# A change to a kernel

A Trainium2 kernel in Tile for eight cores. Each change is traced through the code before it is run; then its result is given, and at the end why.

## The inputs

From the reference program:

~~~python
kernel_name = 'mk_flamingo_gated_d1_seqx_r8_480754'
~~~

The reference program's inputs, by name, type and shape, before any split over the cores:

~~~text
x: bfloat16 [2, 256, 128]
ctx_1024: bfloat16 [2, 512, 128]
g_xattn: bfloat16 [1]
g_ffn: bfloat16 [1]
L0_xattn_Wq1: bfloat16 [128, 512]
L0_xattn_Wk1: bfloat16 [128, 512]
L0_xattn_Wv1: bfloat16 [128, 512]
L0_xattn_Wk2: bfloat16 [128, 512]
L0_xattn_Wv2: bfloat16 [128, 512]
L0_xattn_Wo: bfloat16 [512, 128]
L0_xattn_bo: bfloat16 [128]
L0_ffn_gate_w: bfloat16 [128, 8]
L0_ffn_gate_b: bfloat16 [8]
L0_ffn_w1: bfloat16 [8, 128, 512]
L0_ffn_b1: bfloat16 [8, 512]
L0_ffn_w2: bfloat16 [8, 512, 128]
L0_ffn_b2: bfloat16 [8, 128]
L0_ffn_ws1: bfloat16 [128, 512]
L0_ffn_bs1: bfloat16 [512]
L0_ffn_ws2: bfloat16 [512, 128]
L0_ffn_bs2: bfloat16 [128]
~~~

## The kernel

This version passes the check below.

~~~python
import concourse.bass as bass
import concourse.tile as tile
from concourse import mybir
from concourse.libnrt import ArmIdentity
from concourse.kernels.custom_comms.operand import DstId, get_peer_info, remote_transfer
F32 = mybir.dt.float32
BF16 = mybir.dt.bfloat16
ALU = mybir.AluOpType
ACTF = mybir.ActivationFunctionType
AX = mybir.AxisListType
NARM = 256
PA_OF = {}
for _k in range(NARM):
    _a = ArmIdentity(_k, n=NARM)
    PA_OF[_k // 128, _a.logical] = _a.pa
def half_mask(mask, t):
    bits = [k for k in range(16) if mask >> k & 1]
    return sum(1 << k for k in bits[t::2])
def input_shard_spec():
    return {"x": ("core_a", None, None), "ctx_1024": ("core_a", None, None)}
def kernel(tc, ins, outs):
    nc = tc.nc
    out = outs[0]
    x, ctx = ins["x"], ins["ctx_1024"]
    W = lambda n: ins["L0_xattn_" + n]
    Fw = lambda n: ins["L0_ffn_" + n]
    with tc.sbuf_pool(name="sb", bufs=1) as sb, tc.psum_pool(name="ps", bufs=1) as ps, tc.manual_schedule():
        cnt = [0]
        def T(shape, dt, name):
            cnt[0] += 1
            return sb.tile(shape, dt, name=f"{name}_{cnt[0]}")
        def P(k, shape, dt=F32):
            cnt[0] += 1
            return ps.tile(shape, dt, name=f"p{cnt[0]}", tag=f"b{k}")
        xk = T([128, 2, 128], BF16, "xk")
        cx = T([128, 4, 128], BF16, "cx")
        wq = T([128, 512], BF16, "wq")
        wk1 = T([128, 512], BF16, "wk1")
        wk2 = T([128, 512], BF16, "wk2")
        wv1 = T([128, 512], BF16, "wv1")
        wv2 = T([128, 512], BF16, "wv2")
        wo = T([128, 4, 128], BF16, "wo")
        xr = T([64, 128], BF16, "xr")
        gg = T([128, 2], BF16, "gg")
        bo = T([64, 128], BF16, "bo")
        gw = T([128, 8], BF16, "gw")
        gb = T([128, 8], BF16, "gb")
        b1 = T([128, 512], BF16, "b1")
        b2 = T([128, 128], BF16, "b2")
        w1 = T([128, 9, 512], BF16, "w1")
        w2 = T([128, 9, 4, 128], BF16, "w2")
        nc.sync.dma_start(out=xk[:], in_=x[0, :, :].rearrange("(p t) d -> p t d", t=2))
        nc.scalar.dma_start(out=wk1[:], in_=W("Wk1")[:, :])
        nc.sync.dma_start(out=wk2[:], in_=W("Wk2")[:, :])
        nc.scalar.dma_start(out=cx[:], in_=ctx[0, :, :].rearrange("(p t) d -> p t d", t=4))
        nc.sync.dma_start(out=wq[:], in_=W("Wq1")[:, :])
        nc.sync.dma_start(out=wv1[:], in_=W("Wv1")[:, :])
        nc.sync.dma_start(out=wv2[:], in_=W("Wv2")[:, :])
        nc.sync.dma_start(out=bo[:], in_=W("bo")[:].partition_broadcast(64))
        nc.sync.dma_start(out=wo[:], in_=W("Wo")[:, :].rearrange("(i p) d -> p i d", p=128))
        nc.sync.dma_start(out=w1[:, 0:8, :], in_=Fw("w1")[:, :, :].rearrange("e d h -> d e h"))
        nc.sync.dma_start(out=w1[:, 8, :], in_=Fw("ws1")[:, :])
        zz = T([128, 128], BF16, "zz")
        nc.gpsimd.memset(zz[:], 0.0)
        ident = T([128, 128], BF16, "ident")
        nc.gpsimd.memset(ident[:], 0.0)
        nc.gpsimd.affine_select(out=ident[:], in_=ident[:], compare_op=ALU.not_equal, fill=1.0,
                                base=0, pattern=[[-1, 128]], channel_multiplier=1)
        junk = T([128, 1], F32, "junk")
        nc.scalar.preload_act_table_set("natural_log_exp_and_others")
        qz = T([128, 4, 2, 64], BF16, "qz")
        for hh in range(2):
            nc.vector.memset(qz[64 * (1 - hh):64 * (2 - hh), :, hh, :], 0.0)
        eps = T([128, 1], F32, "eps")
        nc.vector.memset(eps[:], 1e-5)
        onec = T([128, 1], BF16, "onec")
        nc.vector.memset(onec[:], 1.0)
        wvz = T([128, 2, 2, 4, 2, 64], BF16, "wvz")
        xrbc = T([128, 128], F32, "xrbc")
        zT = T([128, 128], BF16, "zT")
        comb = T([128, 128], BF16, "comb")
        combT = T([128, 128], BF16, "combT")
        nc.vector.memset(xrbc[64:128, :], 0.0)
        nc.vector.memset(zT[:, 64:128], 0.0)
        nc.vector.memset(combT[:, 64:128], 0.0)
        nc.vector.memset(comb[:], 0.0)
        onef = T([128, 128], F32, "onef")
        nc.vector.memset(onef[:], 1.0)
        blk = T([128, 128], BF16, "blk")
        nc.vector.memset(blk[:], 0.0)
        nc.vector.memset(blk[0:64, 0:64], 1.0)
        nc.vector.memset(blk[64:128, 64:128], 1.0)
        O = T([128, 4, 128], BF16, "O")
        nc.vector.memset(O[:, :, 64:128], 0.0)
        id2 = T([128, 64], F32, "id2")
        id2t = T([128, 64], F32, "id2t")
        IND = T([128, 9, 64], BF16, "IND")
        nc.vector.tensor_copy(out=IND[:, 0, :], in_=ident[:, 8:9].to_broadcast([128, 64]))
        nc.vector.tensor_copy(out=IND[:, 1:9, :], in_=ident[:, 0:8].unsqueeze(2).to_broadcast([128, 8, 64]))
        nc.vector.tensor_tensor(out=id2[:], in0=ident[:, 0:64], in1=ident[:, 64:128], op=ALU.add)
        jv = nc.vector.partition_id() % 4
        nc.gpsimd.dma_start(out=gg[:, 0:1], in_=ins["g_xattn"][:].partition_broadcast(128))
        nc.gpsimd.dma_start(out=gg[:, 1:2], in_=ins["g_ffn"][:].partition_broadcast(128))
        pw = P(4, [128, 512])
        def warm(n, cols=512):
            for _ in range(n):
                nc.tensor.matmul(pw[:, 0:cols], lhsT=zz[:], rhs=zz[:, 0:1].to_broadcast([128, cols]), start=True, stop=True)
        def tpe(k, src, n):
            p = P(k, [128, n, 128], BF16)
            for i in range(n):
                nc.tensor.transpose(p[:, i, :], src(i), ident[:])
            return p
        warm(6)
        st = T([128, 2, 6], F32, "st")
        mv = T([128, 2, 2], F32, "mv")
        rs = T([128, 2], F32, "rs")
        lv = T([128, 2], F32, "lv")
        xn = T([128, 2, 128], BF16, "xn")
        for t in range(2):
            nc.vector.bn_stats(out=st[:, t, :], in_=xk[:, t, :])
        for t in range(2):
            nc.vector.bn_aggr(out=mv[:, t, :], in_=st[:, t, :])
        nc.scalar.activation(out=lv[:], in_=mv[:, :, 1], func=ACTF.Ln, bias=eps[:])
        nc.scalar.activation(out=rs[:], in_=lv[:], func=ACTF.Exp, scale=-0.5)
        for t in range(2):
            nc.vector.tensor_scalar(out=xn[:, t, :], in0=xk[:, t, :], scalar1=mv[:, t, 0:1], scalar2=rs[:, t:t + 1],
                                    op0=ALU.subtract, op1=ALU.mult)
        jg = nc.gpsimd.partition_id() % 4
        nc.gpsimd.dma_start(out=xr[:], in_=x[0, bass.ds(jg * 64, 64), :].rearrange("(u t) d -> t u d", t=2))
        nc.gpsimd.memset(gb[:], 0.0)
        nc.gpsimd.memset(b2[:], 0.0)
        nc.gpsimd.memset(b1[:], 0.0)
        for hh in range(2):
            for s in range(2):
                nc.gpsimd.memset(wvz[:, s, hh, :, 1 - hh, :], 0.0)
        nc.sync.dma_start(out=b1[0:8, :], in_=Fw("b1")[:, :])
        nc.sync.dma_start(out=b1[8:9, :], in_=Fw("bs1")[:].unsqueeze(0))
        nc.sync.dma_start(out=gw[:], in_=Fw("gate_w")[:, :])
        nc.sync.dma_start(out=gb[0:1, :], in_=Fw("gate_b")[:].unsqueeze(0))
        nc.sync.dma_start(out=w2[:, 8, :, :], in_=Fw("ws2")[:, :].rearrange("(p c) d -> p c d", c=4))
        nc.sync.dma_start(out=w2[:, 0:8, :, :], in_=Fw("w2")[:, :, :].rearrange("e (p c) d -> p e c d", c=4))
        nc.sync.dma_start(out=b2[0:8, :], in_=Fw("b2")[:, :])
        nc.sync.dma_start(out=b2[8:9, :], in_=Fw("bs2")[:].unsqueeze(0))
        for s, wv in enumerate((wv1, wv2)):
            for hh in range(2):
                nc.gpsimd.tensor_copy(out=wvz[:, s, hh, :, hh, :], in_=wv[:].rearrange("p (i h d) -> p i h d", i=4, h=2)[:, :, hh, :])
        cxT = T([128, 4, 128], BF16, "cxT")
        xnT = T([128, 2, 128], BF16, "xnT")
        Q = T([128, 2, 512], BF16, "Q")
        eg = T([128, 2], F32, "eg")
        tgf = T([128, 2], F32, "tgf")
        tg, tf = tgf[:, 0:1], tgf[:, 1:2]
        tfh = T([128, 1], F32, "tfh")
        xrb = T([64, 128], F32, "xrb")
        keysT = [xnT[:, 0, :], xnT[:, 1, :]] + [cxT[:, t, :] for t in range(4)]
        keysN = [xn[:, 0, :], xn[:, 1, :]] + [cx[:, t, :] for t in range(4)]
        GR = ((0, 2), (2, 1), (3, 1))
        pe = [T([128, 6, 128], BF16, f"pe{i}") for i in range(4)]
        X = [T([128, 2, 128], BF16, f"X{i}") for i in range(4)]
        rc = T([128, 4], F32, "rc")
        dg = T([128, 4, 64], BF16, "dg")
        rl = T([128, 4, 64], F32, "rl")
        pX, pO, pL, pB, pSs, pR = {}, {}, {}, {}, {}, {}
        dgm = T([128, 4, 128], BF16, "dgm")
        safe = [False]
        units = [(0, (0, 1)), (0, (2, 3, 4, 5)), (1, (0, 1)), (1, (2, 3, 4, 5)), (2, (0, 1)), (2, (2, 3, 4, 5)), (3, (0, 1, 2)), (3, (3, 4, 5))]
        GI = (0, 0, 1, 2)
        def smm(k):
            i, cs = units[k]
            pS = P((3, 0, 1, 4, 2, 3, 0, 1)[k], [128, len(cs), 128])
            for z, c in enumerate(cs):
                nc.tensor.matmul(pS[:, z, :], lhsT=keysT[c], rhs=Q[:, 0 if c < 2 else 1, i * 128:(i + 1) * 128],
                                 start=z == 0, stop=False if safe[0] else z == len(cs) - 1)
                if safe[0]:
                    nc.tensor.matmul(pS[:, z, :], lhsT=allo[:], rhs=dgm[:, i, :], start=False, stop=z == len(cs) - 1)
            nc.scalar.activation(out=pe[i][:, cs[0]:cs[-1] + 1, :], in_=pS[:], func=ACTF.Exp)
        xqT = T([128, 2, 32], BF16, "xqT")
        wkT = [T([128, 4, 128], BF16, f"wkT{s}") for s in range(2)]
        half = lambda hh: slice(64 * hh, 64 * hh + 64)
        p1 = tpe(0, lambda i: wk1[:, i * 128:(i + 1) * 128], 4)
        p2 = tpe(1, lambda i: wk2[:, i * 128:(i + 1) * 128], 4)
        p3a = tpe(2, lambda i: cx[:, i, :], 2)
        p4 = tpe(3, lambda i: xn[:, i, :], 2)
        nc.scalar.copy(out=wkT[0][:], in_=p1[:])
        nc.scalar.copy(out=wkT[1][:], in_=p2[:])
        nc.scalar.activation(out=eg[:], in_=gg[:], func=ACTF.Exp, scale=-2.0)
        nc.vector.tensor_copy(out=cxT[:, 0:2, :], in_=p3a[:])
        nc.vector.tensor_copy(out=xqT[:], in_=p4[:, :, bass.ds(jv * 32, 32)])
        nc.vector.tensor_copy(out=xnT[:], in_=p4[:])
        p3b = tpe(6, lambda i: cx[:, 2 + i, :], 2)
        nc.scalar.copy(out=cxT[:, 2:4, :], in_=p3b[:])
        nc.vector.tensor_scalar(out=eg[:], in0=eg[:], scalar1=1.0, scalar2=None, op0=ALU.add)
        IS = ((0,), (1,), (2, 3))
        def qmm(b):
            js = IS[b]
            pq = []
            for hh in range(2):
                p = P(((5, 0), (4, 1), (7, 2))[b][hh], [128, len(js), 64])
                for z, i in enumerate(js):
                    nc.tensor.matmul(p[:, z, :], lhsT=wq[:, i * 128:(i + 1) * 128], rhs=xqT[:].rearrange("p t u -> p (t u)"),
                                     start=True, stop=True)
                pq.append(p)
            isl = slice(js[0], js[-1] + 1)
            nc.scalar.activation(out=qz[half(1), isl, 1, :], in_=pq[1][half(1), :, :], func=ACTF.Copy, scale=0.125)
            return lambda: nc.vector.tensor_scalar(out=qz[half(0), isl, 0, :], in0=pq[0][half(0), :, :], scalar1=0.125, scalar2=None, op0=ALU.mult)
        qcopies = {}
        def q2mm(b):
            js = IS[b]
            for s in range(2):
                pQ = P(((5, 0), (4, 1), (2, 3))[b][s], [128, len(js), 2, 64])
                for z, i in enumerate(js):
                    nc.tensor.matmul(pQ[:, z, :, :], lhsT=wkT[s][:, i, :], rhs=qz[:, i, :, :], start=True, stop=True)
                qcopies[b, s] = lambda s=s, pQ=pQ: (nc.vector.tensor_copy if s == 0 or b == 2 else nc.scalar.copy)(
                    out=Q[:, s, 128 * js[0]:128 * js[-1] + 128], in_=pQ[:].rearrange("p i h n -> p (i h n)"))
                if b < 2:
                    qcopies[b, s]()
        qmm(0)()
        nc.vector.reciprocal(out=eg[:], in_=eg[:])
        qmm(1)()
        q3 = qmm(2)
        nc.vector.tensor_scalar(out=tgf[:], in0=eg[:], scalar1=2.0, scalar2=-1.0, op0=ALU.mult, op1=ALU.add)
        q2mm(0); q2mm(1)
        nc.vector.tensor_scalar(out=tfh[:], in0=tf, scalar1=0.5, scalar2=None, op0=ALU.mult)
        nc.vector.tensor_copy(out=comb[:, 8:9], in_=tf)
        q3()
        smm(0); smm(1); smm(2); smm(3)
        q2mm(2)
        qcopies[2, 0]()
        xrb0 = T([64, 128], F32, "xrb0")
        nc.gpsimd.tensor_scalar(out=xrb0[:], in0=bo[:], scalar1=tg[0:64, :], scalar2=None, op0=ALU.mult)
        nc.gpsimd.tensor_tensor(out=xrb[:], in0=xrb0[:], in1=xr[:], op=ALU.add)
        nc.gpsimd.tensor_scalar(out=id2t[:], in0=id2[:], scalar1=tg, scalar2=None, op0=ALU.mult)
        ws = [T([128, 4, 64 >> k], F32, f"ws{k}") for k in range(7)]
        for k in range(7):
            src = wo if k == 0 else ws[k - 1]
            nc.gpsimd.tensor_tensor(out=ws[k][:], in0=src[:, :, 0:64 >> k], in1=src[:, :, 64 >> k:128 >> k], op=ALU.add)
        wm = T([128, 4], BF16, "wm")
        nc.gpsimd.tensor_scalar(out=wm[:], in0=ws[6][:, :, 0], scalar1=-1.0 / 128, scalar2=None, op0=ALU.mult)
        allo = T([128, 128], BF16, "allo")
        nc.gpsimd.memset(allo[:], 1.0)
        iot = T([128, 8], F32, "iot")
        nc.gpsimd.iota(iot[:], pattern=[[1, 8]], base=0, channel_multiplier=0, allow_small_or_imprecise_dtypes=True)
        M = [T([128, 3, 64], BF16, f"M{u}") for u in range(6)]
        for u in range(6):
            nc.gpsimd.memset(M[u][:, (2 if 0 < u < 4 else 1):3, :], 0.0)
        every = T([32, 8, 2, 128], BF16, "every")
        nc.gpsimd.memset(every[:], 0.0)
        str_ = T([64, 6], F32, "str")
        mvr = T([64, 2], F32, "mvr")
        cl = T([128, 4], F32, "cl")
        def check():
            nc.vector.tensor_scalar(out=cl[:], in0=rc[:], scalar1=1e-15, scalar2=1e15, op0=ALU.max, op1=ALU.min)
            nc.vector.tensor_tensor(out=cl[:], in0=cl[:], in1=rc[:], op=ALU.is_equal)
        def checksum():
            p = P(1, [128, 4])
            nc.tensor.matmul(p[:], lhsT=onef[:], rhs=cl[:], start=True, stop=True)
            with nc.allow_low_precision(reason="integer counts up to 512 are exact"):
                nc.vector.tensor_reduce(out=flag[:], in_=p[0:1, :], axis=AX.X, op=ALU.add)
        def lmm(k):
            i, cs = units[k]
            g = GI[i]
            i0, n = GR[g]
            if i == i0 and cs[0] == 0:
                pL[g] = P((5, 5, 4)[g], [128, n])
            for c in cs:
                nc.tensor.matmul(pL[g][:, i - i0:i - i0 + 1], lhsT=pe[i][:, c, :], rhs=onec[:],
                                 start=c == 0 and i == i0, stop=c == 5 and i == i0 + n - 1)
        def xmm(k):
            i, cs = units[k]
            for c in cs:
                if c in (0, 2):
                    pX[i, c // 2] = P({(3, 2): 0, (2, 2): 2}.get((i, c), (7, 6)[c // 2]), [128, 128])
                nc.tensor.matmul(pX[i, 0 if c < 2 else 1][:], lhsT=keysN[c], rhs=pe[i][:, c, :],
                                 start=c in (0, 2), stop=c in (1, 5))
        def xcopy(i, s, eng):
            (nc.scalar.copy if eng == "a" else nc.vector.tensor_copy)(out=X[i][:, s, :], in_=pX[i, s][:])
        def recip(g):
            i0, n = GR[g]
            nc.vector.reciprocal(out=rc[:, i0:i0 + n], in_=pL[g][:])
        def diag(g):
            i0, n = GR[g]
            nc.vector.tensor_tensor(out=dg[:, i0:i0 + n, :], in0=id2t[:].unsqueeze(1).to_broadcast([128, n, 64]),
                                    in1=rc[:, i0:i0 + n].unsqueeze(2).to_broadcast([128, n, 64]), op=ALU.mult)
        def bmm(g):
            i0, n = GR[g]
            pB[g] = P((3, 5, 4)[g], [128, n, 64])
            nc.tensor.matmul(pB[g][:], lhsT=blk[:], rhs=dg[:, i0:i0 + n, :], start=True, stop=True)
        def rlcopy(g, eng):
            i0, n = GR[g]
            (nc.scalar.copy if eng == "a" else nc.vector.tensor_copy)(out=rl[:, i0:i0 + n, :], in_=pB[g][:])
        def omm(g):
            i0, n = GR[g]
            pO[g] = P((2, 6, 1)[g], [128, n, 64])
            for s in range(2):
                for ii in range(n):
                    for hh in range(2):
                        nc.tensor.matmul(pO[g][:, ii, :], lhsT=wvz[:, s, hh, i0 + ii, :, :].rearrange("p h d -> p (h d)"),
                                         rhs=X[i0 + ii][:, s, hh * 64:(hh + 1) * 64],
                                         start=s == 0 and ii == 0 and hh == 0, stop=s == 1 and ii == n - 1 and hh == 1)
        def onorm(g):
            i0, n = GR[g]
            nc.vector.tensor_tensor(out=O[:, i0:i0 + n, 0:64], in0=pO[g][:], in1=rl[:, i0:i0 + n, :], op=ALU.mult)
        def rtmm(g):
            i0, n = GR[g]
            if g == 0:
                pR[1] = P(5, [128, 64])
                nc.tensor.matmul(pR[1][:], lhsT=xrbc[:], rhs=id2[:], start=True, stop=False)
            for i in range(i0, i0 + n):
                nc.tensor.matmul(pR[1][:], lhsT=wm[:, i:i + 1].to_broadcast([128, 128]), rhs=O[:, i, 0:64], start=False, stop=False)
                nc.tensor.matmul(pR[1][:], lhsT=wo[:, i, :], rhs=O[:, i, 0:64], start=False, stop=i == 3)
        def rmm(g):
            i0, n = GR[g]
            if g == 0:
                pR[0] = P(7, [128, 128])
            for i in range(i0, i0 + n):
                nc.tensor.matmul(pR[0][:], lhsT=O[:, i, :], rhs=wo[:, i, :], start=i == 0, stop=i == 3)
        y = T([64, 128], BF16, "y")
        flag = T([1, 1], mybir.dt.int32, "flag")
        pwd = {}
        def warm(n, cols=512):
            for _ in range(n):
                nc.tensor.matmul(pwd[0][:, 0:cols], lhsT=zz[:], rhs=zz[:, 0:1].to_broadcast([128, cols]), start=True, stop=True)
        def run():
            if safe[0]:
                nc.scalar.preload_act_table_set("natural_log_exp_and_others")
            if safe[0]:
                smm(0); smm(1); smm(2); smm(3)
            lmm(0); xmm(0); xcopy(0, 0, "v")
            if not safe[0]:
                qcopies[2, 1]()
            smm(4)
            lmm(1); xmm(1); xcopy(0, 1, "v")
            smm(5); lmm(2); xmm(2); xcopy(1, 0, "v")
            if not safe[0]:
                nc.vector.bn_stats(out=str_[:], in_=xrb[:])
            smm(6); lmm(3); recip(0); xmm(3); xcopy(1, 1, "v"); diag(0)
            if not safe[0]:
                nc.vector.bn_aggr(out=mvr[:], in_=str_[:])
            smm(7); lmm(4); xmm(4); xcopy(2, 0, "v")
            lmm(5); recip(1); xmm(5); xcopy(2, 1, "a"); diag(1)
            bmm(0); rlcopy(0, "a")
            if not safe[0]:
                nc.vector.tensor_scalar(out=xrbc[0:64, :], in0=xrb[:], scalar1=mvr[:, 0:1], scalar2=None, op0=ALU.subtract)
            lmm(6); xmm(6); xcopy(3, 0, "a")
            lmm(7); recip(2); xmm(7); bmm(1); xcopy(3, 1, "a"); rlcopy(1, "a"); diag(2)
            omm(0); onorm(0)
            omm(1); onorm(1)
            bmm(2); rlcopy(2, "a"); omm(2)
            rtmm(0)
            onorm(2)
            if not safe[0]:
                check()
            rtmm(1)
            order = [(8,), (0, 1), (2, 3), (4, 5), (6, 7)]
            b1v = b1[:].rearrange("k (p c) -> k c p", c=4)
            pH = {}
            def bias(u):
                m = len(order[u])
                j = 0 if u == 0 else order[u][0] + 1
                pH[u] = P(u, [128, m, 4, 64])
                for c in range(4):
                    nc.tensor.matmul(pH[u][:, :, c, :], lhsT=b1v[:, c, :], rhs=IND[:, j:j + m, :], start=c == 0, stop=False)
            rtmm(2)
            bias(4)
            sq = T([128, 64], BF16, "sq")
            x2 = T([64, 128], F32, "x2")
            nc.scalar.activation(out=sq[:], in_=pR[1][:], func=ACTF.Square)
            pV = P(6, [128, 64])
            nc.tensor.matmul(pV[:], lhsT=allo[:], rhs=sq[:], start=True, stop=True)
            if not safe[0]:
                checksum()
            bias(3); bias(2); bias(0)
            bias(1)
            lv2 = T([128, 64], F32, "lv2")
            rs2 = T([128, 64], F32, "rs2")
            nc.scalar.activation(out=lv2[:], in_=pV[:], func=ACTF.Ln, bias=eps[:], scale=1.0 / 128)
            nc.scalar.activation(out=rs2[:], in_=lv2[:], func=ACTF.Exp, scale=-0.5)
            nc.scalar.preload_act_table_set("gelu_and_others")
            nc.vector.tensor_tensor(out=zT[:, 0:64], in0=pR[1][:], in1=rs2[:], op=ALU.mult)
            def f1(u):
                for k, e in enumerate(order[u]):
                    w1v = w1[:, e, :].rearrange("d (p c) -> d c p", c=4)
                    for c in range(4):
                        nc.tensor.matmul(pH[u][:, k, c, :], lhsT=w1v[:, c, :], rhs=zT[:, 0:64], start=False,
                                         stop=c == 3 and k == len(order[u]) - 1)
            hs = [T([128, len(es), 4, 64], BF16, f"h{u}") for u, es in enumerate(order)]
            def gelu(u, ks=slice(0, 2)):
                ks = slice(ks.start, min(ks.stop, len(order[u])))
                nc.scalar.activation(out=hs[u][:, ks, :, :], in_=pH[u][:, ks, :, :], func=ACTF.Gelu)
            pY = {}
            def f2(u, ks=(0, 1)):
                es = order[u]
                if u == 4:
                    p = pY[u, ks[0]] = P((5, 0)[ks[0]], [128, 1, 64])
                else:
                    p = pY[u] = P(u, [128, len(es), 64])
                ks = ks[:len(es)]
                for z, k in enumerate(ks):
                    for c in range(4):
                        nc.tensor.matmul(p[:, z, :], lhsT=w2[:, es[k], c, :], rhs=hs[u][:, k, c, :],
                                         start=z == 0 and c == 0, stop=c == 3 and z == len(ks) - 1)
            pG = P(6, [128, 8])
            nc.tensor.matmul(pG[:], lhsT=ident[:, 0:1].to_broadcast([128, 128]), rhs=gb[:], start=True, stop=False)
            nc.tensor.matmul(pG[:], lhsT=zT[:], rhs=gw[:], start=False, stop=True)
            f1(0)
            rmm(0); rmm(1); rmm(2)
            f1(1)
            m8 = T([128, 8], F32, "m8")
            nc.vector.max(out=m8[:], in_=pG[:])
            lg = T([128, 8], F32, "lg")
            nc.vector.tensor_copy(out=lg[:], in_=pG[:])
            nb = T([128, 1], F32, "nb")
            i8 = T([128, 8], mybir.dt.uint32, "i8")
            nc.vector.tensor_scalar(out=nb[:], in0=m8[:, 0:1], scalar1=m8[:, 1:2], scalar2=-0.5, op0=ALU.add, op1=ALU.mult)
            nc.vector.max_index(out=i8[:], in_max=m8[:], in_values=lg[:])
            th = T([128, 8], F32, "th")
            nc.scalar.activation(out=th[:], in_=lg[:], func=ACTF.Tanh, bias=nb[:])
            gelu(0); gelu(1)
            mk = T([128, 2, 8], F32, "mk")
            nc.vector.tensor_tensor(out=mk[:], in0=iot[:].unsqueeze(1).to_broadcast([128, 2, 8]),
                                    in1=i8[:, 0:2].unsqueeze(2).to_broadcast([128, 2, 8]), op=ALU.is_equal)
            sel = T([128, 8], F32, "sel")
            nc.vector.tensor_tensor(out=sel[:], in0=mk[:, 0, :], in1=mk[:, 1, :], op=ALU.add)
            nc.vector.tensor_scalar(out=sel[:], in0=sel[:], scalar1=tfh[:], scalar2=None, op0=ALU.mult)
            nc.vector.scalar_tensor_tensor(out=comb[:, 0:8], in0=th[:], scalar=1.0, in1=sel[:], op0=ALU.add, op1=ALU.mult)
            f1(2); gelu(2)
            nc.vector.tensor_tensor(out=x2[:], in0=pR[0][0:64, :], in1=xrb[:], op=ALU.add)
            f1(3); f1(4)
            f2(0)
            nc.vector.tensor_scalar(out=M[0][:, 0, :], in0=pY[0][:, 0, :], scalar1=tf, scalar2=None, op0=ALU.mult)
            Cb = T([128, 8, 64], F32, "Cb")
            pC = []
            for b in range(2):
                p = P((5, 7)[b], [128, 4, 64])
                for k in range(4):
                    nc.tensor.matmul(p[:, k, :], lhsT=comb[:, 4 * b + k:4 * b + k + 1].to_broadcast([128, 128]), rhs=ident[:, 0:64],
                                     start=k == 0, stop=k == 3)
                pC.append(p)
                nc.vector.tensor_copy(out=Cb[:, 4 * b:4 * b + 4, :], in_=p[:])
            pCT = P(6, [128, 64])
            nc.tensor.matmul(pCT[:], lhsT=comb[:], rhs=ident[:, 0:64], start=True, stop=True)
            gelu(3); gelu(4, slice(0, 1)); gelu(4, slice(1, 2))
            nc.scalar.copy(out=combT[:, 0:64], in_=pCT[:])
            def mm(u, ks=slice(0, 2)):
                e = order[u][ks.start]
                n = ks.stop - ks.start
                src = pY[u][:, ks, :] if u < 4 else pY[u, ks.start][:]
                dst = M[u][:, ks, :] if u < 4 else M[u + ks.start][:, 0:1, :]
                nc.vector.tensor_tensor(out=dst, in0=src, in1=Cb[:, e:e + n, :], op=ALU.mult)
            def zmm(u, k):
                nc.tensor.matmul(pZ[:], lhsT=(M[u][:, k:k + 2, :] if u < 4 else M[u + k][:, 0:2, :]).rearrange("p a b -> p (a b)"), rhs=ident[:], start=u == 0,
                                 stop=u == 4 and k == 1)
            f2(1); mm(1)
            f2(2); mm(2)
            f2(3)
            mm(3)
            pZ = P(7, [128, 128])
            f2(4, (0,)); mm(4, slice(0, 1))
            zmm(0, 0); zmm(1, 0)
            f2(4, (1,))
            zmm(1, 1)
            zmm(2, 0); zmm(2, 1)
            zmm(3, 0); zmm(3, 1)
            nc.tensor.matmul(pZ[:], lhsT=combT[:], rhs=b2[:], start=False, stop=False)
            zmm(4, 0)
            mm(4, slice(1, 2))
            zmm(4, 1)
            nc.vector.tensor_tensor(out=y[:], in0=pZ[0:64, :], in1=x2[:], op=ALU.add)
        run()
        ok = nc.values_load(flag[0:1, 0:1], engines=[mybir.EngineType.PE, mybir.EngineType.Activation, mybir.EngineType.DVE],
                            min_val=0, max_val=1024)
        with tc.If(ok < 512):
            safe[0] = True
            for i in range(4):
                mx = T([128, 3], F32, "mx")
                for s, keys in enumerate((xnT, cxT)):
                    p = P(s, [128, 256 * (1 + s)])
                    nc.tensor.matmul(p[:], lhsT=Q[:, s, i * 128:(i + 1) * 128], rhs=keys[:].rearrange("p a b -> p (a b)"), start=True, stop=True)
                    nc.vector.reduce_max(out=mx[:, s:s + 1], in_=p[:], axis=AX.X)
                nc.vector.tensor_scalar(out=mx[:, 2:3], in0=mx[:, 0:1], scalar1=mx[:, 1:2], scalar2=-1.0, op0=ALU.max, op1=ALU.mult)
                nc.vector.tensor_scalar(out=dgm[:, i, :], in0=ident[:], scalar1=mx[:, 2:3], scalar2=None, op0=ALU.mult)
            run()
        with tc.collective(replica_groups=[list(range(8))], shared_outs=[every[:]], sems=1) as cc:
            (recv,) = cc.sems
            for arm in tc.SwitchCoreId([mybir.EngineType.Pool], n=NARM):
                r = arm.logical % 8
                base = arm.logical - r
                dst = PA_OF[arm.node_id_4, base]
                info = get_peer_info(arm.pa, dst)
                cc.remote_dma_fused([
                    remote_transfer(dst_ids=[DstId(rid=info.peer_routing_id, pnc=info.peer_pid)],
                                    dma_engine_mask=half_mask(info.peer_dma_mask, t), remote_sem=recv.sem,
                                    src=y[32 * t:32 * t + 32, :], dst=every[:, r, t, :])
                    for t in range(2)])
                if r == 0:
                    total = sum(bin(get_peer_info(PA_OF[arm.node_id_4, base + k], dst).peer_dma_mask).count("1") for k in range(8))
                    cc.wait_inc(recv, total, acquire=[every[:]])
        nc.sync.dma_start(out=out[:, :, :].rearrange("b s d -> (b s) d").rearrange("(r u t) f -> u r (t f)", r=8, t=2), in_=every[:].rearrange("u r t f -> u r (t f)"))
~~~

## The check

Each version is built for the chip and then run in the instruction-level simulator with its race detector on. The run must end, and the outputs must be finite and agree with the reference within bounds. A version can fail by a data race, a semaphore race, a deadlock, NaN or inf, wrong values, a read of memory that it has not written, or a refusal by the build. The simulator fills memory that was never written with NaN and refuses most reads of bytes that still belong to an earlier tile. Tile gives a tile its slot at its first write; tiles of one tag take their slots in the order in which the code first writes them, while other ready work may be reordered; a deadlock over slots is found when the kernel is built. The race detector takes semaphore waits and drains, with what follows from them, as order. Queue order serves between TensorE's matmuls and transposes, except in the row-tile case below; on another engine it does not order a compute instruction's write after an earlier compute instruction's read, whatever the distance. It also counts as data races, when nothing orders them, two engines on one PSUM bank and 32-partition quadrant, reads included; two matmuls from different row tiles of one tiling mode into one bank and quadrant; and two Pool instructions in which different Q7 cores both read or both write the same 16 partitions, the cores being counted from each operand's start partition. A wait on an engine's compute instruction covers its earlier compute instructions. Most reads of SBUF or PSUM bytes last written under another tensor's name are refused, padding included.

## Change 1, to the kernel above

~~~diff
--- before.py
+++ after.py
@@ -84,8 +84,6 @@
         nc.vector.memset(zT[:, 64:128], 0.0)
         nc.vector.memset(combT[:, 64:128], 0.0)
         nc.vector.memset(comb[:], 0.0)
-        onef = T([128, 128], F32, "onef")
-        nc.vector.memset(onef[:], 1.0)
         blk = T([128, 128], BF16, "blk")
         nc.vector.memset(blk[:], 0.0)
         nc.vector.memset(blk[0:64, 0:64], 1.0)
@@ -248,12 +246,13 @@
         str_ = T([64, 6], F32, "str")
         mvr = T([64, 2], F32, "mvr")
         cl = T([128, 4], F32, "cl")
+        clb = T([128, 4], BF16, "clb")
         def check():
             nc.vector.tensor_scalar(out=cl[:], in0=rc[:], scalar1=1e-15, scalar2=1e15, op0=ALU.max, op1=ALU.min)
-            nc.vector.tensor_tensor(out=cl[:], in0=cl[:], in1=rc[:], op=ALU.is_equal)
+            nc.vector.tensor_tensor(out=clb[:], in0=cl[:], in1=rc[:], op=ALU.is_equal)
         def checksum():
-            p = P(1, [128, 4])
-            nc.tensor.matmul(p[:], lhsT=onef[:], rhs=cl[:], start=True, stop=True)
+            p = P(0, [128, 4])
+            nc.tensor.matmul(p[:], lhsT=allo[:], rhs=clb[:], start=True, stop=True)
             with nc.allow_low_precision(reason="integer counts up to 512 are exact"):
                 nc.vector.tensor_reduce(out=flag[:], in_=p[0:1, :], axis=AX.X, op=ALU.add)
         def lmm(k):
@@ -303,7 +302,7 @@
         def rtmm(g):
             i0, n = GR[g]
             if g == 0:
-                pR[1] = P(5, [128, 64])
+                pR[1] = P(3, [128, 64])
                 nc.tensor.matmul(pR[1][:], lhsT=xrbc[:], rhs=id2[:], start=True, stop=False)
             for i in range(i0, i0 + n):
                 nc.tensor.matmul(pR[1][:], lhsT=wm[:, i:i + 1].to_broadcast([128, 128]), rhs=O[:, i, 0:64], start=False, stop=False)
@@ -320,7 +319,24 @@
         def warm(n, cols=512):
             for _ in range(n):
                 nc.tensor.matmul(pwd[0][:, 0:cols], lhsT=zz[:], rhs=zz[:, 0:1].to_broadcast([128, cols]), start=True, stop=True)
-        def run():
+        order = [(8,), (0, 1), (2, 3), (4, 5), (6, 7)]
+        UB = (0, 1, 2, 5, 4)
+        b1v = b1[:].rearrange("k (p c) -> k c p", c=4)
+        pH = {}
+        sq = T([128, 64], BF16, "sq")
+        lv2 = T([128, 64], F32, "lv2")
+        rs2 = T([128, 64], F32, "rs2")
+        m8 = T([128, 8], F32, "m8")
+        lg = T([128, 8], F32, "lg")
+        nb = T([128, 1], F32, "nb")
+        def bias(u):
+            m = len(order[u])
+            j = 0 if u == 0 else order[u][0] + 1
+            pH[u] = P(UB[u], [128, m, 4, 64])
+            for c in range(4):
+                nc.tensor.matmul(pH[u][:, :, c, :], lhsT=b1v[:, c, :], rhs=IND[:, j:j + m, :], start=c == 0, stop=False)
+        okr = []
+        def attend():
             if safe[0]:
                 nc.scalar.preload_act_table_set("natural_log_exp_and_others")
             if safe[0]:
@@ -343,40 +359,29 @@
                 nc.vector.tensor_scalar(out=xrbc[0:64, :], in0=xrb[:], scalar1=mvr[:, 0:1], scalar2=None, op0=ALU.subtract)
             lmm(6); xmm(6); xcopy(3, 0, "a")
             lmm(7); recip(2); xmm(7); bmm(1); xcopy(3, 1, "a"); rlcopy(1, "a"); diag(2)
+            if not safe[0]:
+                check()
             omm(0); onorm(0)
             omm(1); onorm(1)
             bmm(2); rlcopy(2, "a"); omm(2)
             rtmm(0)
             onorm(2)
             if not safe[0]:
-                check()
+                checksum()
             rtmm(1)
-            order = [(8,), (0, 1), (2, 3), (4, 5), (6, 7)]
-            b1v = b1[:].rearrange("k (p c) -> k c p", c=4)
-            pH = {}
-            def bias(u):
-                m = len(order[u])
-                j = 0 if u == 0 else order[u][0] + 1
-                pH[u] = P(u, [128, m, 4, 64])
-                for c in range(4):
-                    nc.tensor.matmul(pH[u][:, :, c, :], lhsT=b1v[:, c, :], rhs=IND[:, j:j + m, :], start=c == 0, stop=False)
             rtmm(2)
-            bias(4)
-            sq = T([128, 64], BF16, "sq")
-            x2 = T([64, 128], F32, "x2")
             nc.scalar.activation(out=sq[:], in_=pR[1][:], func=ACTF.Square)
             pV = P(6, [128, 64])
             nc.tensor.matmul(pV[:], lhsT=allo[:], rhs=sq[:], start=True, stop=True)
             if not safe[0]:
-                checksum()
-            bias(3); bias(2); bias(0)
-            bias(1)
-            lv2 = T([128, 64], F32, "lv2")
-            rs2 = T([128, 64], F32, "rs2")
+                okr.append(nc.values_load(flag[0:1, 0:1], engines=[mybir.EngineType.PE, mybir.EngineType.Activation, mybir.EngineType.DVE],
+                                          min_val=0, max_val=1024))
             nc.scalar.activation(out=lv2[:], in_=pV[:], func=ACTF.Ln, bias=eps[:], scale=1.0 / 128)
             nc.scalar.activation(out=rs2[:], in_=lv2[:], func=ACTF.Exp, scale=-0.5)
             nc.scalar.preload_act_table_set("gelu_and_others")
             nc.vector.tensor_tensor(out=zT[:, 0:64], in0=pR[1][:], in1=rs2[:], op=ALU.mult)
+        def ffn():
+            x2 = T([64, 128], F32, "x2")
             def f1(u):
                 for k, e in enumerate(order[u]):
                     w1v = w1[:, e, :].rearrange("d (p c) -> d c p", c=4)
@@ -391,27 +396,25 @@
             def f2(u, ks=(0, 1)):
                 es = order[u]
                 if u == 4:
-                    p = pY[u, ks[0]] = P((5, 0)[ks[0]], [128, 1, 64])
+                    p = pY[u, ks[0]] = P((3, 0)[ks[0]], [128, 1, 64])
                 else:
-                    p = pY[u] = P(u, [128, len(es), 64])
+                    p = pY[u] = P(UB[u], [128, len(es), 64])
                 ks = ks[:len(es)]
                 for z, k in enumerate(ks):
                     for c in range(4):
                         nc.tensor.matmul(p[:, z, :], lhsT=w2[:, es[k], c, :], rhs=hs[u][:, k, c, :],
                                          start=z == 0 and c == 0, stop=c == 3 and z == len(ks) - 1)
+            bias(0); bias(1)
             pG = P(6, [128, 8])
             nc.tensor.matmul(pG[:], lhsT=ident[:, 0:1].to_broadcast([128, 128]), rhs=gb[:], start=True, stop=False)
             nc.tensor.matmul(pG[:], lhsT=zT[:], rhs=gw[:], start=False, stop=True)
+            nc.vector.max(out=m8[:], in_=pG[:])
+            nc.vector.tensor_copy(out=lg[:], in_=pG[:])
+            nc.vector.tensor_scalar(out=nb[:], in0=m8[:, 0:1], scalar1=m8[:, 1:2], scalar2=-0.5, op0=ALU.add, op1=ALU.mult)
             f1(0)
             rmm(0); rmm(1); rmm(2)
             f1(1)
-            m8 = T([128, 8], F32, "m8")
-            nc.vector.max(out=m8[:], in_=pG[:])
-            lg = T([128, 8], F32, "lg")
-            nc.vector.tensor_copy(out=lg[:], in_=pG[:])
-            nb = T([128, 1], F32, "nb")
             i8 = T([128, 8], mybir.dt.uint32, "i8")
-            nc.vector.tensor_scalar(out=nb[:], in0=m8[:, 0:1], scalar1=m8[:, 1:2], scalar2=-0.5, op0=ALU.add, op1=ALU.mult)
             nc.vector.max_index(out=i8[:], in_max=m8[:], in_values=lg[:])
             th = T([128, 8], F32, "th")
             nc.scalar.activation(out=th[:], in_=lg[:], func=ACTF.Tanh, bias=nb[:])
@@ -423,15 +426,15 @@
             nc.vector.tensor_tensor(out=sel[:], in0=mk[:, 0, :], in1=mk[:, 1, :], op=ALU.add)
             nc.vector.tensor_scalar(out=sel[:], in0=sel[:], scalar1=tfh[:], scalar2=None, op0=ALU.mult)
             nc.vector.scalar_tensor_tensor(out=comb[:, 0:8], in0=th[:], scalar=1.0, in1=sel[:], op0=ALU.add, op1=ALU.mult)
-            f1(2); gelu(2)
+            bias(2); f1(2); gelu(2)
             nc.vector.tensor_tensor(out=x2[:], in0=pR[0][0:64, :], in1=xrb[:], op=ALU.add)
-            f1(3); f1(4)
+            bias(3); f1(3); bias(4); f1(4)
             f2(0)
             nc.vector.tensor_scalar(out=M[0][:, 0, :], in0=pY[0][:, 0, :], scalar1=tf, scalar2=None, op0=ALU.mult)
             Cb = T([128, 8, 64], F32, "Cb")
             pC = []
             for b in range(2):
-                p = P((5, 7)[b], [128, 4, 64])
+                p = P((3, 7)[b], [128, 4, 64])
                 for k in range(4):
                     nc.tensor.matmul(p[:, k, :], lhsT=comb[:, 4 * b + k:4 * b + k + 1].to_broadcast([128, 128]), rhs=ident[:, 0:64],
                                      start=k == 0, stop=k == 3)
@@ -466,10 +469,8 @@
             mm(4, slice(1, 2))
             zmm(4, 1)
             nc.vector.tensor_tensor(out=y[:], in0=pZ[0:64, :], in1=x2[:], op=ALU.add)
-        run()
-        ok = nc.values_load(flag[0:1, 0:1], engines=[mybir.EngineType.PE, mybir.EngineType.Activation, mybir.EngineType.DVE],
-                            min_val=0, max_val=1024)
-        with tc.If(ok < 512):
+        attend()
+        with tc.If(okr[0] < 512):
             safe[0] = True
             for i in range(4):
                 mx = T([128, 3], F32, "mx")
@@ -479,7 +480,8 @@
                     nc.vector.reduce_max(out=mx[:, s:s + 1], in_=p[:], axis=AX.X)
                 nc.vector.tensor_scalar(out=mx[:, 2:3], in0=mx[:, 0:1], scalar1=mx[:, 1:2], scalar2=-1.0, op0=ALU.max, op1=ALU.mult)
                 nc.vector.tensor_scalar(out=dgm[:, i, :], in0=ident[:], scalar1=mx[:, 2:3], scalar2=None, op0=ALU.mult)
-            run()
+            attend()
+        ffn()
         with tc.collective(replica_groups=[list(range(8))], shared_outs=[every[:]], sems=1) as cc:
             (recv,) = cc.sems
             for arm in tc.SwitchCoreId([mybir.EngineType.Pool], n=NARM):
~~~

### Trace

1. Hunks in order.
- `onef` (SBUF, fp32) and its memset go.
- `clb` [128,4] bf16 is added. `check` writes it, and `checksum` uses `allo` and `clb` in tag b0 instead of b1.
- `pR[1]` moves from b5 to b3.
- `order`, `b1v`, `pH`, `sq`, `lv2`, `rs2`, `m8`, `lg`, `nb` and `bias` move out of `run`, and `UB` is added. `bias` now takes bank `UB[u]`, that is 0, 1, 2, 5, 4.
- `run` is split into `attend` and `ffn`. `check` moves before `omm(0)`, `checksum` before `rtmm(1)`, and `values_load` goes inside `attend`.
- `f2` takes `UB[u]`, and (3,0) for u=4. `bias` calls move next to `f1`. `pC[0]` moves from b5 to b3.
- The If holds the max loop and a second `attend`; `ffn` runs once after it.

2. Does anything still name `onef`? Its only reader was `checksum`, now `lhsT=allo[:]`. `allo` is [128,128] bf16, filled by `nc.gpsimd.memset(allo[:], 1.0)` before `attend` is traced, so the name exists and is written. Both matmul operands are bf16 in SBUF and the output is fp32 [128,4] in PSUM. Legal.

3. Does the count survive bf16? `is_equal` yields 0 or 1, exact in bf16. Products accumulate in fp32: 128 per column and 512 over four. `tensor_reduce` to the int32 `flag` keeps its `allow_low_precision` block. The test `< 512` is false for normal inputs.

4. `check` reads all four columns of `rc`. `recip(0)` writes 0:2, `recip(1)` 2:3, `recip(2)` 3:4. The last is emitted on the line just above the moved call, so every column is written. `clb` is written under its own name before `checksum` reads it.

5. Tag b0 in `attend`: `smm(1)`, `smm(6)`, then `pX[3,1]` through the key (3,2) in `xmm(6)`, then checksum. `pX[3,1]` is finished in `xmm(7)` and read by `xcopy(3, 1, "a")`, both before `checksum`. The checksum tile's one reader is the reduce. No tile of b0 is needed after its successor is first written, so no slot cycle forms here.

6. Tag b3: `smm(0)`, `pQ` of `q2mm(2)` s=1, `smm(5)`, `pB[0]`, `pR[1]`. `qcopies[2, 1]()` is emitted before `smm(5)`, the Exp of `smm(5)` before `bmm(0)`, and `rlcopy(0, "a")` before `rtmm(0)`. `pR[1]` stays open through `rtmm(2)` and is read by Square and by the `zT` multiply. Does another b3 tile start in between? `checksum` is b0 and `pV` b6, so none does. Its `start=True` comes once and the rest accumulate with no other group in bank 3.

7. The remaining attend banks: b5 holds `pL[0]`, `pL[1]`, `pB[1]`, each consumed by `recip(0)`, `recip(1)`, `rlcopy(1)` before the next first write. b1 ends with `pO[2]`, read by `onorm(2)`. b2 ends with `pO[0]`, b4 with `pB[2]`, b6 with `pV`, b7 with `pX[3,0]`. All have their readers inside `attend`.

8. Could PE and DVE wait on each other around the moved check? DVE order is diag(2), check, onorm(0), onorm(1), onorm(2), reduce. PE order is omm(0), omm(1), bmm(2), omm(2), rtmm(0), checksum, rtmm(1), rtmm(2). The checksum needs `clb`, which waits only on `recip(2)`; the reduce needs checksum; rtmm(2) needs onorm(2), which precedes the reduce. No cycle.

9. The loaded flag. `checksum` writes `flag` before `values_load`, and the load runs only when `safe[0]` is false, so `okr` has one entry. The loaded engines are PE, Activation and DVE, the same three that execute the If body: the max loop and `attend` use matmul, scalar and vector operations only. The instructions between load and If use no register value.

10. Values across the If. `ffn` reads `zT`, `O`, `xrb` and constants; none is a PSUM tile from either `attend`. Both branches end with `zT` and `O` complete under the same SBUF names. In the safe branch `xrbc` is not rewritten, but the first pass wrote rows 0:64 and the memset rows 64:128. `sq`, `lv2`, `rs2` are rewritten with tracked dependencies.

11. Activation tables. Both paths end with `preload_act_table_set("gelu_and_others")`, and the safe path first reloads the natural-log/exp set. So Tanh and Gelu after the If meet the same set on either path.

12. `pG` in b6 is the sharpest cross-If reuse: its first matmul reads `ident` and `gb`, not `zT`, so `zT` does not order it after the Ln that reads `pV`. The slot does: `pG` gets b6 only after `pV` is released, a release that depends on the Ln. The generated waits at the join are not printed; the dependency itself is.

13. `ffn` banks by hand. bias(0) and bias(1) open b0 and b1, and f1(0), f1(1) close them. rmm opens b7, read by `x2` before `pC[1]` takes b7. bias(2) is b2, bias(3) b5, bias(4) b4. f2(0) takes b0 after gelu(0). `pC[0]` takes b3, copied to `Cb`; then f2(4,(0,)) takes b3. f2(1), f2(2), f2(3) take b1, b2, b5 after gelu(1), gelu(2), gelu(3), all emitted earlier. f2(4,(1,)) takes b0 after the `M[0]` multiply read `pY[0]`. `pZ` takes b7 after the second `Cb` copy.

14. Does a `start` wipe an open group? bias(u) clears only its own bank at c==0, and no two open `pH` share a bank. bias(2), (3), (4) each precede their f1, so f1 with `start=False` adds to the bias.

15. Moved names: `m8`, `lg` and `nb` are written after `pG` and before `max_index` and Tanh. `pCT` reuses b6 after `lg` is copied. `safe[0]` is True when `ffn` is traced, yet nothing in it tests that flag. `y` is written once and the collective reads it. Fewer tiles are created, since the FFN is no longer traced twice, so space shrinks.

16. No fault was found. The riskiest access is the first `pG` matmul after the If in the bank `pV` held; the tag b6 release after `lv2`'s Ln closes it. The forecast is that the check is passed, with residual doubt over dependencies carried across the untaken branch.

Verdict before the run: it passes the check (chance of passing: 82 in 100).

### Result

The version passed the check.

## Why change 1 passed

A near version read memory that it had not written, or went out of bounds:

~~~text
concourse.bass_interp.WorkerFailure: Worker process crashed during simulation: 1 (exit code 1), 2 (exit code 1), 3 (exit code 1), 4 (exit code 1), 5 (exit code 1), 6 (exit code 1), 7 (exit code 1), 8 (exit code 1)
Worker 1 raised RuntimeError: Attempt to read data for psum tensor p185_802 (id: 91) accessed memory that's potentially conflicting with
- p140_548 (line 34, id: 50)
(The other workers' errors are in this exception's `raised`, and on stderr.)
~~~

From that version to this one:

~~~diff
--- before.py
+++ after.py
@@ -371,5 +371,4 @@
             rtmm(1)
             rtmm(2)
-            bias(4)
             nc.scalar.activation(out=sq[:], in_=pR[1][:], func=ACTF.Square)
             pV = P(6, [128, 64])
@@ -378,16 +377,8 @@
                 okr.append(nc.values_load(flag[0:1, 0:1], engines=[mybir.EngineType.PE, mybir.EngineType.Activation, mybir.EngineType.DVE],
                                           min_val=0, max_val=1024))
-            bias(3); bias(2); bias(0)
-            bias(1)
             nc.scalar.activation(out=lv2[:], in_=pV[:], func=ACTF.Ln, bias=eps[:], scale=1.0 / 128)
             nc.scalar.activation(out=rs2[:], in_=lv2[:], func=ACTF.Exp, scale=-0.5)
             nc.scalar.preload_act_table_set("gelu_and_others")
             nc.vector.tensor_tensor(out=zT[:, 0:64], in0=pR[1][:], in1=rs2[:], op=ALU.mult)
-            pG = P(6, [128, 8])
-            nc.tensor.matmul(pG[:], lhsT=ident[:, 0:1].to_broadcast([128, 128]), rhs=gb[:], start=True, stop=False)
-            nc.tensor.matmul(pG[:], lhsT=zT[:], rhs=gw[:], start=False, stop=True)
-            nc.vector.max(out=m8[:], in_=pG[:])
-            nc.vector.tensor_copy(out=lg[:], in_=pG[:])
-            nc.vector.tensor_scalar(out=nb[:], in0=m8[:, 0:1], scalar1=m8[:, 1:2], scalar2=-0.5, op0=ALU.add, op1=ALU.mult)
         def ffn():
             x2 = T([64, 128], F32, "x2")
@@ -414,4 +405,11 @@
                         nc.tensor.matmul(p[:, z, :], lhsT=w2[:, es[k], c, :], rhs=hs[u][:, k, c, :],
                                          start=z == 0 and c == 0, stop=c == 3 and z == len(ks) - 1)
+            bias(0); bias(1)
+            pG = P(6, [128, 8])
+            nc.tensor.matmul(pG[:], lhsT=ident[:, 0:1].to_broadcast([128, 128]), rhs=gb[:], start=True, stop=False)
+            nc.tensor.matmul(pG[:], lhsT=zT[:], rhs=gw[:], start=False, stop=True)
+            nc.vector.max(out=m8[:], in_=pG[:])
+            nc.vector.tensor_copy(out=lg[:], in_=pG[:])
+            nc.vector.tensor_scalar(out=nb[:], in0=m8[:, 0:1], scalar1=m8[:, 1:2], scalar2=-0.5, op0=ALU.add, op1=ALU.mult)
             f1(0)
             rmm(0); rmm(1); rmm(2)
@@ -429,7 +427,7 @@
             nc.vector.tensor_scalar(out=sel[:], in0=sel[:], scalar1=tfh[:], scalar2=None, op0=ALU.mult)
             nc.vector.scalar_tensor_tensor(out=comb[:, 0:8], in0=th[:], scalar=1.0, in1=sel[:], op0=ALU.add, op1=ALU.mult)
-            f1(2); gelu(2)
+            bias(2); f1(2); gelu(2)
             nc.vector.tensor_tensor(out=x2[:], in0=pR[0][0:64, :], in1=xrb[:], op=ALU.add)
-            f1(3); f1(4)
+            bias(3); f1(3); bias(4); f1(4)
             f2(0)
             nc.vector.tensor_scalar(out=M[0][:, 0, :], in0=pY[0][:, 0, :], scalar1=tf, scalar2=None, op0=ALU.mult)
~~~

The riskiest place is the join after `with tc.If(okr[0] < 512):`. `attend()` is traced twice and `ffn()` once. Python therefore binds `pH[u]` to whichever `bias(u)` was traced last.

In the near version, `bias(4)` and `bias(3); bias(2); bias(0)` with `bias(1)` stood inside `attend`. The second trace rebound `pH` to tiles written only inside the If, while `f1` and `gelu` after the join used them. With 512 counted the arm is not taken, so the bytes would still belong to the first attend's tiles.

The message fits: a read for psum tensor `p185_802` conflicts with `p140_548`. Each `T` and `P` call adds one to `cnt[0]`, and `P` puts that count in the tile's name. Counted through the near version, number 140 is the tile of `bias(0)` in the first `attend` and number 185 that of `bias(0)` in the second, so both are `pH[0]`. The near version's `pG` tiles are numbers 142 and 187, which the message does not name, and `max` and `tensor_copy` consumed each inside `attend`.

Here `bias(0); bias(1)` and `bias(2); f1(2)`, `bias(3); f1(3); bias(4); f1(4)` stand in `ffn`, so each PSUM group opens and closes after the join. Only SBUF tiles such as `zT` and `O` cross it, under the same names from either trace. In the earlier kernel each whole `run()` opened and consumed its own `pH`.

The deciding rule comes from the check and the message: most reads of bytes last written under another tensor's name are refused. The taken arm is not run.

On a chip. No chip run of this version is shown, and a pass in the simulator leaves that open.

The trace in hindsight. The forecast was right. Step 10 decided it: what crosses the join is SBUF, and "none is a PSUM tile from either `attend`". Step 14 adds that biases precede their `f1` in `ffn`. 

Step 16 names `pG` in b6 as the riskiest access. The near run makes the rebinding of `pH` by a second trace the likelier danger, and the trace never says that Python name would change tiles. The pass settles step 12's doubt about the join's unprinted waits for the path the simulator ran; the taken arm stays not run.

To carry over. When a traced function is split around an `If` and its first part is traced again inside the arm, check that no PSUM tile opened in that part is used after the join through a Python name that the second trace rebinds.
